# A change to a kernel

A Trainium2 kernel in raw Bass. Each change is traced through the code before it is run; then its result is given, and at the end why.

## The inputs

From the reference program:

~~~python
kernel_name = 'mk_decoder_postln_d1_seqx_r4_0bc2cd'
~~~

The reference program's inputs, by name, type and shape:

~~~text
x: float32 [32, 112, 256]
ctx_1024: float32 [32, 375, 256]
mask_BxS2_bf1: bool [32, 375]
L0_attn_W_in: float32 [256, 256]
L0_attn_Kx: float32 [128, 1, 3]
L0_attn_Kz: float32 [128, 1, 3]
L0_attn_W_xproj: float32 [32, 128]
L0_attn_W_dt: float32 [128, 16]
L0_attn_b_dt: float32 [128]
L0_attn_A_log: float32 [128, 8]
L0_attn_D: float32 [128]
L0_attn_W_out: float32 [256, 256]
L0_xattn_Wq: float32 [256, 1024]
L0_xattn_Wk: float32 [256, 1024]
L0_xattn_Wv: float32 [256, 1024]
L0_xattn_Wo: float32 [1024, 256]
L0_xattn_inv_temp: float32 [16]
L0_ffn_Wr: float32 [256, 8]
L0_ffn_br: float32 [8]
L0_ffn_W1: float32 [8, 256, 1024]
L0_ffn_b1: float32 [8, 1024]
L0_ffn_W2: float32 [8, 1024, 256]
L0_ffn_b2: float32 [8, 256]
~~~

## The kernel

This version passes the check below. Parts that the changes do not touch are left out, as marked.

~~~python
from contextlib import ExitStack
import concourse.bass as bass
from concourse import mybir
F32 = mybir.dt.float32
BF16 = mybir.dt.bfloat16
I32 = mybir.dt.int32
U8 = mybir.dt.uint8
ALU = mybir.AluOpType
ACT = mybir.ActivationFunctionType
AX_X = mybir.AxisListType.X
B, T, C = 32, 112, 256
S2 = 375
KC = C // 128
INNER, NSTATE, RANK, TAPS = 128, 8, 16, 3
# ... lines 15 to 20 stand in the diff
SC, NSC = 125, 3
TOPK = 32
E = 8
N = B * T
HID = 1024
HM = HID // 128
CAP = N * 2 // E
NT = CAP // 128
HALF = CAP // 2
CX = C + 2
TB = -(-KC * NT // 4)
NOWHERE = 1 << 20
SEL_STEP, VAL_STEP, COUNT_STEP = 14, 15, 19
GONE = -3e38
LN_EPS = 1e-5
CLIP_LO, CLIP_HI = 1e-4, 1.0
SOFTPLUS_CAP = 10.0
def wait_apart(eng, met, *waits):
    waits = [(sem, value if isinstance(value, int) else eng.to_reg(value)) for sem, value in waits]
    eng.wait_ge(met, 1)
    for sem, value in waits:
        eng.wait_ge(sem, value)
def decoder_kernel(nc, out, ins):
    ctx = ExitStack()
    with ctx:
        def sb(name, shape, dt=F32):
            return ctx.enter_context(nc.sbuf_tensor(name, shape, dt))
        xres = sb("xres", [T, B + 1, CX])
        ident_sb = sb("ident_sb", [128, 128])
        logits = sb("logits", [T, B, E])
# ... lines 51 to 62 stand in the diff
            return ctx.enter_context(nc.sbuf_tensor("m_" + name, shape, dt))
        def ps(name, shape, dt=F32):
            return ctx.enter_context(nc.psum_tensor("m_" + name, shape, dt))
        def sem(name):
# ... lines 67 to 92 stand in the diff
        mv = sb("mv", [T, GB, 2])
        veps = sb("veps", [T, GB])
# ... lines 95 to 309 stand in the diff
        def sb(name, shape, dt=F32):
            return ctx.enter_context(nc.sbuf_tensor("x_" + name, shape, dt))
        def ps(name, shape, dt=F32):
            return ctx.enter_context(nc.psum_tensor("x_" + name, shape, dt))
        def sem(name):
            return ctx.enter_context(nc.semaphore("x_" + name))
        wq = sb("wq", [128, KC, INNERX])
        wk = sb("wk", [128, KC, INNERX])
        wv = sb("wv", [128, KC, INNERX])
        wo = sb("wo", [128, PAIRS, C])
        wr = sb("wr", [128, KC, E])
        br_sb = sb("br_sb", [T, E])
# ... lines 322 to 326 left out
        xT = sb("xT_att", [128, KC, T])
# ... lines 328 to 342 left out
        summed = sb("summed_att", [T, C])
        stats = sb("stats_att", [T, 6])
        mv = sb("mv_att", [T, 2])
        veps = sb("veps_att", [T, 1])
        rstd = sb("rstd_att", [T, 1])
# ... lines 348 to 353 left out
        o_ps = ps("o_ps", [T, 2, 512])
        w_ps = ps("w_ps", [128, 2, 512])
        loaded = sem("att_loaded")
# ... lines 357 to 359 left out
        half_done = sem("att_half_done")
# ... lines 361 to 364 left out
        nmax_done, exp_done, kept_done, p_done = sem("nmax_done"), sem("exp_done"), sem("kept_done"), sem("p_done")
# ... lines 366 to 368 left out
        sum_done, stats_done, mv_done = sem("sum_done"), sem("stats_done_att"), sem("mv_done_att")
        veps_done, rstd_done, x2_done = sem("veps_done_att"), sem("rstd_done_att"), sem("x2_done")
        x2T_done, x2T_copied = sem("x2T_done"), sem("x2T_copied")
        stage_done, x2_kept = sem("stage_done"), sem("x2_kept")
        lg_done, lg_copied = sem("lg_done"), sem("lg_copied")
        LOADS = 16 * 9
        scale = float(DH) ** -0.5
        def run(eng, batch, lead_in, lead_out):
            lead_in((0, 0, 0))
            batch((0, 0, 0), (1, 0, 1), False, True)
            with eng.Fori(0, B // 2 - 1) as i:
                batch((2 * i + 1, i, 1), (2 * i + 2, i + 1, 0), True, True)
                batch((2 * i + 2, i + 1, 0), (2 * i + 3, i + 1, 1), True, True)
            batch((B - 1, B // 2 - 1, 1), (B, B // 2, 0), True, False)
            lead_out((B - 1, B // 2 - 1, 1))
        block = ctx.enter_context(nc.Block())
        @block.sync
        def _(sp):
            sp.dma_start(mask_u8[:], mask).then_inc(loaded, 16)
            sp.dma_start(wq[:], Wq.rearrange("(k p) e -> p k e", p=128)).then_inc(loaded, 16)
            sp.dma_start(temp[:], inv_temp.rearrange("(a h) -> a h", a=1).to_broadcast([128, H])).then_inc(loaded, 16)
            sp.dma_start(wk[:], Wk.rearrange("(k p) e -> p k e", p=128)).then_inc(loaded, 16)
            sp.dma_start(pick[:], mask_pick).then_inc(loaded, 16)
            sp.dma_start(wv[:], Wv.rearrange("(k p) e -> p k e", p=128)).then_inc(loaded, 16)
            sp.dma_start(wo[:], Wo.rearrange("(k p) e -> p k e", p=128)).then_inc(loaded, 16)
            sp.dma_start(wr[:], Wr.rearrange("(k p) e -> p k e", p=128)).then_inc(loaded, 16)
            sp.dma_start(br_sb[:], br.rearrange("(a h) -> a h", a=1).to_broadcast([T, E])).then_inc(loaded, 16)
            src = ctxT.rearrange("b (k p) s -> b p k s", p=128)
            for b in range(2):
                sp.dma_start(ctx_sb[b][:], src[b]).then_inc(ctx_loaded[b], 16)
            with sp.Fori(0, B // 2 - 1) as i:
                for p in range(2):
                    sp.wait_ge(loaded, LOADS)
                    sp.wait_ge(v_done, (2 * i + p) * PAIRS + PAIRS)
                    sp.dma_start(ctx_sb[p][:], src[bass.ds(2 * i + p + 2, 1)].rearrange("b p k s -> p (b k) s")).then_inc(
                        ctx_loaded[p], 16)
# ... lines 405 to 574 left out
        def _(act):
# ... lines 576 to 594 left out
            def prob_copy(b, p, hh):
                n, _, _ = b
# ... lines 597 to 601 left out
            def score_copy(b, p, hh):
                n, _, _ = b
# ... lines 604 to 608 left out
            def exps(b, p, hh):
                n, _, _ = b
                h = 2 * p + hh
                act.wait_ge(nmax_done, n * H + h + 1)
                if not (isinstance(n, int) and n == 0 and h < 4):
                    act.wait_ge(pT_done, n * H + (h - 3))
                act.activation(prob[:, h % 4, :], s_sb[:, h % 4, :], ACT.Exp, bias=nmax[:, h % 4:h % 4 + 1], scale=scale,
                               accum_out=full_sum[:, h:h + 1]).then_inc(exp_done, 1)
            def out_copy(b, half):
                n, _, _ = b
                act.wait_ge(oT_done, n * 2 + half + 1)
                if not (isinstance(n, int) and n == 0):
                    act.wait_ge(wo_done, n)
                act.activation(oT[:, 4 * half:4 * half + 4, :].rearrange("p q t -> p (q t)"), w_ps[:, 1, 0:4 * T],
                               ACT.Copy).then_inc(oT_copied, 1)
# ... lines 624 to 630 stand in the diff
            def lead_in(b):
                x_copy(0)
                for p in range(PAIRS):
                    keys_queries(b, p)
                    if p > 1:
                        values(b, p - 2)
                x_copy(1)
                score_copy(b, 0, 0)
# ... lines 639 to 691 left out
            def norm(n):
                pool.wait_ge(veps_done, n + 1)
                pool.tensor_tensor(rstd[:], veps[:], neghalf[:], ALU.pow).then_inc(rstd_done, 1)
# ... lines 695 to 744 left out
        def _(dve):
            def half_out(b, half, part):
                n, _, _ = b
# ... lines 748 to 764 left out
            def residual(b, part):
                n, _, _ = b
                xr = xres[:, bass.ds(n, 1), 0:C].rearrange("p b c -> p (b c)")
                if part == 0:
                    dve.wait_ge(wo_done, n + 1)
                    dve.tensor_tensor(summed[:], w_ps[0:T, 1, 0:C], xr, ALU.add).then_inc(sum_done, 1)
                if part == 1:
                    dve.wait_ge(sum_done, n + 1)
                    dve.bn_stats(stats[:], summed[:]).then_inc(stats_done, 1)
                if part == 2:
                    dve.wait_ge(wq_done, 1)
                    dve.wait_ge(stats_done, n + 1)
                    dve.bn_aggr(mv[:], stats[:]).then_inc(mv_done, 1)
                if part == 3:
                    dve.wait_ge(mv_done, n + 1)
# ... lines 780 to 787 stand in the diff
                dve.wait_ge(lg_done, n + 1)
                dve.tensor_tensor(logits[:, bass.ds(n, 1), :].rearrange("p b e -> p (b e)"), w_ps[0:T, 1, 0:E], br_sb[:],
                                  ALU.add).then_inc(lg_copied, 1)
            def before(b):
                return (b[0] - 1, None, None)
            def lead_in(b):
                dve.memset(v[:, :, :, DH:DH + 1], 1.0)
                dve.memset(mask_bias[:], 0.0).then_inc(masked, 1)
                dve.wait_ge(masked, 1)
                dve.wait_ge(loaded, LOADS)
                dve.tensor_scalar(mask_bias[0:B, :], mask_u8[:], 1.0, 1e30, ALU.subtract, ALU.mult).then_inc(masked, 1)
                for k in range(KC):
                    w = wq[:, k, :].rearrange("p (h d) -> p h d", h=H)
                    last = dve.tensor_tensor(w, w, temp[:].unsqueeze(2).to_broadcast([128, H, DH]), ALU.mult)
                last.then_inc(wq_done, 1)
            def batch(b, nb, has_prev, has_next):
                n = b[0]
                for j in range(PAIRS):
                    for r in range(TOPK // 8):
                        for hh in range(2):
                            h = 2 * j + hh
                            src = s_sb[:, h % 4, :] if r == 0 else work[:, hh, :]
# ... lines 810 to 842 left out
def expert_phase(nc, xres, logits, ident_sb, lower, W1, b1T, W2, b2, fin, xg, out):
    ctx = ExitStack()
    with ctx:
        def sb(name, shape, dt=F32):
            return ctx.enter_context(nc.sbuf_tensor("e_" + name, shape, dt))
        def ps(name, shape, dt=F32):
            return ctx.enter_context(nc.psum_tensor("e_" + name, shape, dt))
        def sem(name):
            return ctx.enter_context(nc.semaphore("e_" + name))
# ... lines 852 to 858 left out
        sel = sb("sel", [T, B, E], BF16)
# ... lines 860 to 878 left out
        ysum = sb("ysum_e", [128, 2, C])
        yrow = [sb(f"yrow{i}", [128, NT, C]) for i in range(2)]
        part = [sb(f"part{i}", [T, 2, GB, C]) for i in range(2)]
        stats = sb("stats_e", [T, GB, 6])
        mv = sb("mv_e", [T, GB, 2])
        veps = sb("veps_e", [T, GB])
        rstd = sb("rstd_e", [T, GB])
        neghalf = sb("neghalf_e", [T, GB])
        t_ps = ps("t_ps", [128, 2, 512])
        h_ps = ps("h_ps_e", [128, 4, 512])
        y_ps = ps("y_ps", [128, 2, 512])
# ... lines 890 to 892 left out
        exp_done = sem("gate_exp_done")
# ... lines 894 to 899 left out
        h_done, h_copied = sem("h_done_e"), sem("h_copied")
        y_done, y_added, y_scaled = sem("y_done_e"), sem("y_added"), sem("y_scaled")
# ... lines 902 to 904 left out
        stats_done, mv_done, veps_done, rstd_done = sem("stats_done_e"), sem("mv_done_e"), sem("veps_done_e"), sem("rstd_done_e")
        norm_done = sem("norm_done_e")
        o_sent = [sem(f"o_sent{i}") for i in range(2)]
        block = ctx.enter_context(nc.Block())
# ... lines 909 to 1058 left out
        def _(dve):
# ... lines 1060 to 1063 left out
            def step(ins):
                ins.then_inc(d, 1)
                n[0] += 1
                dve.wait_ge(d, n[0])
# ... lines 1068 to 1131 left out
            for g in range(GROUPS):
                pt = part[g % 2]
                xr = xres[:, g * GB:(g + 1) * GB, 0:C]
# ... lines 1135 to 1137 left out
                dve.tensor_tensor(pt[:, 0], pt[:, 0], xr, ALU.add).then_inc(add2_done, 1)
                dve.wait_ge(add2_done, g + 1)
                for b in range(GB):
                    last = dve.bn_stats(stats[:, b, :], pt[:, 0, b, :])
                last.then_inc(stats_done, 1)
                dve.wait_ge(stats_done, g + 1)
                for b in range(GB):
                    last = dve.bn_aggr(mv[:, b, :], stats[:, b, :])
                last.then_inc(mv_done, 1)
                dve.wait_ge(mv_done, g + 1)
                dve.tensor_scalar(veps[:], mv[:, :, 1], LN_EPS, None, ALU.add).then_inc(veps_done, 1)
                dve.wait_ge(rstd_done, g + 1)
# ... lines 1150 to 1175 stand in the diff
    from concourse import bacc
    from concourse.bass_utils import run_bass_kernel_spmd
    a = {k: np.asarray(v) for k, v in inputs.items()}
    tri = np.triu(np.ones((T, T)), 1)
# ... lines 1180 to 1188 stand in the diff
        "W_inT": a["L0_attn_W_in"].T,
        "Kx": a["L0_attn_Kx"],
        "Kz": a["L0_attn_Kz"],
        "W_xprojT": a["L0_attn_W_xproj"].T,
        "W_dtT": a["L0_attn_W_dt"].T,
        "b_dt": a["L0_attn_b_dt"],
        "A_log": a["L0_attn_A_log"],
        "D": a["L0_attn_D"],
        "W_outT": a["L0_attn_W_out"].T,
        "ctxT": a["ctx_1024"].transpose(0, 2, 1),
        "mask": a["mask_BxS2_bf1"].view(np.uint8),
# ... lines 1200 to 1216 left out
    feeds, ins = {}, {}
    for name, value in arrays.items():
        value = np.ascontiguousarray(value)
        feeds[f"in_{name}"] = value
        ins[name] = nc.dram_tensor(f"in_{name}", value.shape, mybir.dt.from_np(value.dtype), kind="ExternalInput").ap()
# ... lines 1222 to 1225 left out
~~~

## The check

Each version is built for the chip and then run in the instruction-level simulator with its race detector on. The run must end, and the outputs must be finite and agree with the reference within bounds. A version can fail by a data race, a semaphore race, a deadlock, NaN or inf, wrong values, a read of memory that it has not written, or a refusal by the build. The simulator fills memory that was never written with NaN and refuses most reads of bytes that still belong to an earlier tile.

## Change 1, to the kernel above

~~~diff
--- before.py
+++ after.py
@@ -15,6 +15,8 @@
 GB = 4
 GROUPS = B // GB
 GT = GB * T
+DT_AT, BC_AT, BC_ROWS = 32, (0, 64, 96), 112
+BLANK_ROWS = 8
 H, DH = 16, 64
 INNERX = H * DH
 PAIRS = H // 2
@@ -51,12 +53,11 @@
         fin = nc.dram_tensor("fin", [2 * N, C], F32).ap()
         xg = nc.dram_tensor("xg", [E * CAP, CX], F32).ap()
         state_space_phase(nc, xres, ident_sb, ins["xT"], ins["x"], ins["W_inT"], ins["Kx"], ins["Kz"], ins["W_xprojT"],
-                          ins["W_dtT"], ins["b_dt"], ins["A_log"], ins["D"], ins["W_outT"], ins["rows_sel"], ins["ident"])
-        clear_phase(nc, fin, xg)
+                          ins["W_dtT"], ins["b_dt"], ins["A_log"], ins["D"], ins["W_outT"], ins["rows_sel"], ins["ident"], fin, xg)
         attention_phase(nc, xres, logits, ident_sb, ins["ctxT"], ins["mask"], ins["mask_pick"], ins["Wq"], ins["Wk"], ins["Wv"],
                         ins["Wo"], ins["inv_temp"], ins["Wr"], ins["br"])
         expert_phase(nc, xres, logits, ident_sb, ins["lower"], ins["W1"], ins["b1T"], ins["W2"], ins["b2"], fin, xg, out)
-def state_space_phase(nc, xres, ident_sb, xT, x, W_inT, Kx, Kz, W_xprojT, W_dtT, b_dt, A_log, D, W_outT, rows_sel, ident):
+def state_space_phase(nc, xres, ident_sb, xT, x, W_inT, Kx, Kz, W_xprojT, W_dtT, b_dt, A_log, D, W_outT, rows_sel, ident, fin, xg):
     ctx = ExitStack()
     with ctx:
         def sb(name, shape, dt=F32):
@@ -67,26 +68,30 @@
             return ctx.enter_context(nc.semaphore("m_" + name))
         w_in = sb("w_in", [128, KC, 2 * INNER])
         w_xp = sb("w_xp", [INNER, RANK + 2 * NSTATE])
-        w_dt = sb("w_dt", [RANK, INNER])
+        w_rep = sb("w_rep", [INNER, BC_ROWS])
+        w_dt = sb("w_dt", [DT_AT + RANK, INNER])
         w_out = sb("w_out", [INNER, 2, C])
         taps = sb("taps", [INNER, 2, TAPS])
         bdt = sb("bdt", [INNER, 1])
         skip = sb("skip", [INNER, 1])
+        dskip = sb("dskip", [INNER, INNER])
         alog = sb("alog", [INNER, NSTATE])
         aneg = sb("aneg", [INNER, NSTATE])
-        atmp = sb("atmp", [INNER, 3, NSTATE])
-        sel = sb("sel", [2 * NSTATE, 2 * NSTATE, 128])
-        bc_sign = sb("bc_sign", [2 * NSTATE, 1])
-        xt = sb("xt", [128, KC, GT])
+        atmp = sb("atmp", [INNER, 2, NSTATE])
+        sel = sb("sel", [BC_ROWS, 2 * NSTATE, 128], BF16)
+        bc_sign = sb("bc_sign", [BC_ROWS, 1])
+        blank = sb("blank", [128, BLANK_ROWS, CX])
+        xt = [sb(f"xt{i}", [128, KC, GT]) for i in range(2)]
         pad = sb("pad", [INNER, 2, GB, T + 2])
         conv = sb("conv", [INNER, 2, GT])
-        xz = sb("xz", [INNER, 2, GT])
-        dt_sb = sb("dt_sb", [RANK, GT])
-        bc_sb = sb("bc_sb", [2 * NSTATE, GT])
+        xz = [sb(f"xz{i}", [INNER, 2, GT]) for i in range(2)]
+        dt_sb = sb("dt_sb", [DT_AT + RANK, GT])
+        bc = sb("bc", [BC_ROWS, GT])
+        bc_rest = sb("bc_rest", [BC_ROWS, GT])
+        bc_parts = [sb(f"bc_parts{i}", [BC_ROWS, GT], BF16) for i in range(2)]
         dl = sb("dl", [INNER, 4, GT])
-        decay = sb("decay", [INNER, NSTATE, GT])
+        decay = [sb(f"decay{i}", [INNER, NSTATE, GT]) for i in range(2)]
         drive = sb("drive", [INNER, NSTATE, GT])
-        ysum = sb("ysum", [INNER, GT])
         y = sb("y", [INNER, GT])
         stats = sb("stats", [T, GB, 6])
         summed = sb("summed", [T, GB, C])
@@ -95,215 +100,384 @@
         rstd = sb("rstd", [T, GB])
         neghalf = sb("neghalf", [T, GB])
         h_ps = ps("h_ps", [128, 2, 512])
-        p_ps = ps("p_ps", [128, 2, 512])
-        row_ps = ps("row_ps", [128, 4, 512])
+        p_ps = ps("p_ps", [128, 512])
+        row_ps = ps("row_ps", [128, 2, 512])
+        y_ps = ps("y_ps", [128, 512])
+        o_ps = ps("o_ps", [T, 2, 512])
         loaded = sem("weights_loaded")
-        x_loaded = sem("x_loaded")
-        ready = sem("setup_ready")
-        a_step = sem("a_step")
-        half_done = sem("half_done")
-        h_done = sem("h_done")
-        pad_done = sem("pad_done")
-        taps_done = sem("taps_done")
-        conv_done = sem("conv_done")
-        xz_done = sem("xz_done")
-        proj_done = sem("proj_done")
-        dtbc_done = sem("dtbc_done")
-        draw_done = sem("draw_done")
-        dcap_done = sem("dcap_done")
-        exp_done = sem("exp_done")
-        log_done = sem("log_done")
-        um_done = sem("um_done")
-        dfix_done = sem("dfix_done")
-        dsum_done = sem("dsum_done")
-        delta_done = sem("delta_done")
-        decay_done = sem("decay_done")
-        row_done = sem("row_done")
-        row_used = sem("row_used")
-        clip_done = sem("clip_done")
-        drive_done = sem("drive_done")
-        starts_done = sem("starts_done")
-        scan_done = sem("scan_done")
-        reduce_done = sem("reduce_done")
-        y_done = sem("y_done")
-        out_done = sem("out_done")
-        res_done = sem("res_done")
-        stats_done = sem("stats_done")
-        mv_done = sem("mv_done")
-        veps_done = sem("veps_done")
-        rstd_done = sem("rstd_done")
-        norm_done = sem("norm_done")
-        LOADS = 14
+        x_loaded = [sem(f"x_loaded{i}") for i in range(2)]
+        ready, a_step, half_done, set_done = sem("setup_ready"), sem("a_step"), sem("half_done"), sem("set_done")
+        blank_done, cleared = sem("blank_done"), sem("cleared")
+        h_done, pad_done, taps_done, conv_done = sem("h_done"), sem("pad_done"), sem("taps_done"), sem("conv_done")
+        xz_done, proj_done, bc_done, dt_done = sem("xz_done"), sem("proj_done"), sem("bc_done"), sem("dt_done")
+        part_done, rest_done, split_done = sem("part_done"), sem("rest_done"), sem("split_done")
+        draw_done, dcap_done, exp_done, log_done = sem("draw_done"), sem("dcap_done"), sem("exp_done"), sem("log_done")
+        um_done, dfix_done, dsum_done, delta_done = sem("um_done"), sem("dfix_done"), sem("dsum_done"), sem("delta_done")
+        decay_done, row_done, row_used = sem("decay_done"), sem("row_done"), sem("row_used")
+        clip_done, drive_done, starts_done, scan_done = sem("clip_done"), sem("drive_done"), sem("starts_done"), sem("scan_done")
+        ysum_done, y_done, out_done, res_done = sem("ysum_done"), sem("y_done"), sem("out_done"), sem("res_done")
+        stats_done, mv_done, veps_done = sem("stats_done"), sem("mv_done"), sem("veps_done")
+        rstd_done, norm_done = sem("rstd_done"), sem("norm_done")
+        LOADS = 16 * 11
+        NR = 2 * NSTATE
+        def run(eng, project, step, finish):
+            project((0, 0, 0))
+            step((0, 0, 0), (1, 0, 1))
+            with eng.Fori(0, GROUPS // 2 - 1) as i:
+                step((2 * i + 1, i, 1), (2 * i + 2, i + 1, 0))
+                step((2 * i + 2, i + 1, 0), (2 * i + 3, i + 1, 1))
+            step((GROUPS - 1, GROUPS // 2 - 1, 1), None)
+            finish((GROUPS - 1, GROUPS // 2 - 1, 1))
+        def is_first(k, below=1):
+            return isinstance(k, int) and k < below
         block = ctx.enter_context(nc.Block())
         @block.sync
         def _(sp):
+            def load(k, q):
+                xt_src = xT.rearrange("(k p) n -> p k n", p=128)
+                x_src = x.rearrange("b t c -> t b c")
+                if isinstance(k, int):
+                    sp.dma_start(xt[q][:], xt_src[:, :, k * GT:(k + 1) * GT]).then_inc(x_loaded[q], 16)
+                    sp.dma_start(xres[:, k * GB:(k + 1) * GB, 0:C], x_src[:, k * GB:(k + 1) * GB, :]).then_inc(x_loaded[q], 16)
+                else:
+                    sp.dma_start(xt[q][:], xt_src[:, :, bass.ds(k * GT, GT)]).then_inc(x_loaded[q], 16)
+                    sp.dma_start(xres[:, bass.ds(k * GB, GB), 0:C], x_src[:, bass.ds(k * GB, GB), :]).then_inc(x_loaded[q], 16)
             sp.dma_start(w_in[:], W_inT.rearrange("(k p) e -> p k e", p=128)).then_inc(loaded, 16)
-            sp.dma_start(w_xp[:], W_xprojT).then_inc(loaded, 16)
-            sp.dma_start(w_dt[:], W_dtT).then_inc(loaded, 16)
-            sp.dma_start(w_out[:], W_outT.rearrange("(k p) e -> p k e", p=128)).then_inc(loaded, 16)
+            load(0, 0)
             sp.dma_start(taps[:, 0, :], Kx.rearrange("c a k -> c (a k)")).then_inc(loaded, 16)
             sp.dma_start(taps[:, 1, :], Kz.rearrange("c a k -> c (a k)")).then_inc(loaded, 16)
+            sp.dma_start(w_xp[:], W_xprojT).then_inc(loaded, 16)
+            sp.dma_start(w_dt[DT_AT:DT_AT + RANK, :], W_dtT).then_inc(loaded, 16)
             sp.dma_start(bdt[:], b_dt.rearrange("(c a) -> c a", a=1)).then_inc(loaded, 16)
             sp.dma_start(skip[:], D.rearrange("(c a) -> c a", a=1)).then_inc(loaded, 16)
             sp.dma_start(alog[:], A_log).then_inc(loaded, 16)
+            sp.dma_start(ident_sb[:], ident).then_inc(loaded, 16)
             sp.dma_start(sel[:], rows_sel).then_inc(loaded, 16)
-            sp.dma_start(ident_sb[:], ident).then_inc(loaded, 16)
-            with sp.Fori(0, GROUPS) as g:
-                sp.wait_ge(loaded, 16 * 11)
-                sp.wait_ge(h_done, g)
-                sp.wait_ge(x_loaded, 32 * g)
-                sp.dma_start(xt[:], xT.rearrange("(k p) n -> p k n", p=128)[:, :, bass.ds(g * GT, GT)]).then_inc(x_loaded, 16)
-                sp.dma_start(xres[:, bass.ds(g * GB, GB), 0:C], x.rearrange("b t c -> t b c")[:, bass.ds(g * GB, GB), :]).then_inc(x_loaded, 16)
+            sp.dma_start(w_out[:], W_outT.rearrange("(k p) e -> p k e", p=128)).then_inc(loaded, 16)
+            load(1, 1)
+            sp.wait_ge(blank_done, 2)
+            n = 0
+            for i in range(E * CAP // (128 * BLANK_ROWS)):
+                sp.dma_start(xg.rearrange("(i p r) c -> i p r c", p=128, r=BLANK_ROWS)[i], blank[:]).then_inc(cleared, 16)
+                n += 1
+            for i in range(2 * N // (128 * BLANK_ROWS)):
+                sp.dma_start(fin.rearrange("(i p r) c -> i p r c", p=128, r=BLANK_ROWS)[i], blank[:, :, 0:C]).then_inc(cleared, 16)
+                n += 1
+            with sp.Fori(0, GROUPS // 2 - 1) as i:
+                for q in range(2):
+                    sp.wait_ge(loaded, LOADS)
+                    sp.wait_ge(h_done, 2 * i + q + 1)
+                    load(2 * i + q + 2, q)
+            sp.wait_ge(cleared, 16 * n)
         @block.tensor
         def _(pe):
-            pe.wait_ge(loaded, 16 * 11)
-            with pe.Fori(0, GROUPS) as g:
-                pe.wait_ge(x_loaded, 32 * (g + 1))
-                pe.wait_ge(dcap_done, g)
+            def h_product(k, half_k, q):
+                pe.wait_ge(x_loaded[q], 32 * (half_k + 1))
+                if not is_first(k):
+                    pe.wait_ge(pad_done, 2 * k)
+                    pe.wait_ge(dcap_done, k)
                 for half in range(2):
-                    for k in range(KC):
-                        mm = pe.matmul(h_ps[:, half, 0:GT], w_in[:, k, half * INNER:(half + 1) * INNER], xt[:, k, :],
-                                       start=(k == 0), stop=(k == KC - 1))
+                    for c in range(KC):
+                        mm = pe.matmul(h_ps[:, half, 0:GT], w_in[:, c, half * INNER:(half + 1) * INNER], xt[q][:, c, :],
+                                       start=(c == 0), stop=(c == KC - 1))
                 mm.then_inc(h_done, 1)
-                pe.wait_ge(xz_done, g + 1)
-                pe.wait_ge(res_done, g)
-                pe.matmul(p_ps[0:RANK, 0, 0:GT], w_xp[:, 0:RANK], xz[:, 0, :], start=True, stop=True)
-                pe.matmul(p_ps[0:2 * NSTATE, 1, 0:GT], w_xp[:, RANK:], xz[:, 0, :], start=True, stop=True).then_inc(proj_done, 1)
-                pe.wait_ge(dtbc_done, g + 1)
-                pe.matmul(h_ps[:, 0, 0:GT], w_dt[:], dt_sb[:], start=True, stop=True).then_inc(draw_done, 1)
-                for r in range(2 * NSTATE):
-                    n = g * (2 * NSTATE) + (r - 4)
-                    if r >= 4:
-                        pe.wait_ge(row_used, n + 1)
-                    else:
-                        pe.wait_ge(row_used, g * (2 * NSTATE))
-                    pe.matmul(row_ps[:, r % 4, 0:GT], sel[:, r, :], bc_sb[:], start=True, stop=True).then_inc(row_done, 1)
-                pe.wait_ge(y_done, g + 1)
+            def low_rank(k, q):
+                pe.wait_ge(xz_done, 2 * k + 1)
+                if not is_first(k):
+                    pe.wait_ge(dt_done, k)
+                pe.matmul(p_ps[0:BC_ROWS, 0:GT], w_rep[:], xz[q][:, 0, :], start=True, stop=True).then_inc(proj_done, 1)
+            def raw_delta(k):
+                pe.wait_ge(dt_done, k + 1)
+                pe.matmul(h_ps[:, 0, 0:GT], w_dt[DT_AT:DT_AT + RANK, :], dt_sb[DT_AT:DT_AT + RANK, :],
+                          start=True, stop=True).then_inc(draw_done, 1)
+            def row(k, q, r):
+                if not (is_first(k) and r < 2):
+                    pe.wait_ge(row_used, k * NR + (r - 1))
+                pe.matmul(row_ps[:, r % 2, 0:GT], sel[:, r, :], bc_parts[q][:], start=True, stop=True).then_inc(row_done, 1)
+            def out_product(k, q):
+                pe.wait_ge(y_done, k + 1)
+                if not is_first(k):
+                    pe.wait_ge(res_done, k)
                 for b in range(GB):
                     at = slice((b % 2) * C, (b % 2 + 1) * C)
-                    pe.matmul(p_ps[0:T, b // 2, at], y[:, b * T:(b + 1) * T], w_out[:, 0, :], start=True, stop=False)
-                    mm = pe.matmul(p_ps[0:T, b // 2, at], xz[:, 1, b * T:(b + 1) * T], w_out[:, 1, :], start=False, stop=True)
+                    pe.matmul(o_ps[:, b // 2, at], y[:, b * T:(b + 1) * T], w_out[:, 0, :], start=True, stop=False)
+                    mm = pe.matmul(o_ps[:, b // 2, at], xz[q][:, 1, b * T:(b + 1) * T], w_out[:, 1, :], start=False, stop=True)
                 mm.then_inc(out_done, 1)
+            def project(a):
+                k, half_k, q = a
+                pe.wait_ge(loaded, LOADS)
+                h_product(k, half_k, q)
+                pe.wait_ge(ready, 1)
+                low_rank(k, q)
+                raw_delta(k)
+            def step(a, nx):
+                k, _, q = a
+                pe.wait_ge(split_done, k + 1)
+                row(k, q, 0)
+                row(k, q, 1)
+                if nx:
+                    h_product(*nx)
+                for r in range(2, NSTATE):
+                    row(k, q, r)
+                if not is_first(k):
+                    out_product(k - 1, 1 - q)
+                row(k, q, NSTATE)
+                row(k, q, NSTATE + 1)
+                if nx:
+                    low_rank(nx[0], nx[2])
+                    raw_delta(nx[0])
+                if not is_first(k):
+                    pe.wait_ge(y_done, k)
+                pe.matmul(y_ps[:, 0:GT], dskip[:], xz[q][:, 0, :], start=True, stop=False)
+                for s in range(NSTATE):
+                    pe.wait_ge(row_used, k * NR + NSTATE + s + 1)
+                    mm = pe.matmul(y_ps[:, 0:GT], ident_sb[:], drive[:, s, :], start=False, stop=(s == NSTATE - 1))
+                    if s + 2 < NSTATE:
+                        row(k, q, NSTATE + s + 2)
+                mm.then_inc(ysum_done, 1)
+            def finish(a):
+                out_product(a[0], a[2])
+            run(pe, project, step, finish)
         @block.scalar
         def _(act):
-            act.wait_ge(loaded, 16 * 11)
-            act.activation(atmp[:, 0, :], alog[:], ACT.Abs).then_inc(a_step, 1)
-            act.wait_ge(a_step, 1)
-            act.activation(atmp[:, 0, :], atmp[:, 0, :], ACT.Exp, scale=-1.0).then_inc(a_step, 1)
-            act.wait_ge(a_step, 2)
-            act.activation(atmp[:, 0, :], atmp[:, 0, :], ACT.Ln, bias=1.0).then_inc(a_step, 1)
-            act.wait_ge(ready, 1)
-            with act.Fori(0, GROUPS) as g:
-                act.wait_ge(h_done, g + 1)
-                act.wait_ge(conv_done, 2 * g)
+            def pad_copy(k):
+                act.wait_ge(h_done, k + 1)
+                if not is_first(k):
+                    act.wait_ge(conv_done, 2 * k)
                 for half in range(2):
                     act.activation(pad[:, half, :, 1:T + 1], h_ps[:, half, 0:GT].rearrange("p (b t) -> p b t", b=GB),
                                    ACT.Copy).then_inc(pad_done, 1)
-                act.wait_ge(out_done, g)
+            def silu(k, q):
+                if not is_first(k, 2):
+                    act.wait_ge(out_done, k - 1)
                 for half in range(2):
-                    act.wait_ge(conv_done, 2 * g + half + 1)
-                    act.activation(xz[:, half, :], conv[:, half, :], ACT.Silu).then_inc(xz_done, 1) if half else \
-                        act.activation(xz[:, half, :], conv[:, half, :], ACT.Silu)
-                act.wait_ge(proj_done, g + 1)
-                act.activation(bc_sb[:], p_ps[0:2 * NSTATE, 1, 0:GT], ACT.Tanh, scale=bc_sign[:, 0:1])
-                act.activation(dt_sb[:], p_ps[0:RANK, 0, 0:GT], ACT.Copy).then_inc(dtbc_done, 1)
-                act.wait_ge(dcap_done, g + 1)
+                    act.wait_ge(conv_done, 2 * k + half + 1)
+                    act.activation(xz[q][:, half, :], conv[:, half, :], ACT.Silu).then_inc(xz_done, 1)
+            def low_rank(k):
+                act.wait_ge(proj_done, k + 1)
+                if not is_first(k):
+                    act.wait_ge(split_done, k)
+                act.activation(bc[:], p_ps[0:BC_ROWS, 0:GT], ACT.Tanh, scale=bc_sign[:, 0:1]).then_inc(bc_done, 1)
+                act.activation(dt_sb[DT_AT:DT_AT + RANK, :], p_ps[DT_AT:DT_AT + RANK, 0:GT], ACT.Copy).then_inc(dt_done, 1)
+            def soft(k):
+                act.wait_ge(dcap_done, k + 1)
                 act.activation(dl[:, 1, :], dl[:, 0, :], ACT.Exp).then_inc(exp_done, 1)
-                act.wait_ge(exp_done, g + 1)
+                act.wait_ge(exp_done, k + 1)
                 act.activation(dl[:, 2, :], dl[:, 1, :], ACT.Ln, bias=1.0).then_inc(log_done, 1)
-                act.wait_ge(delta_done, g + 1)
+            def decays(k, q):
+                act.wait_ge(delta_done, k + 1)
+                if not is_first(k, 2):
+                    act.wait_ge(scan_done, k - 1)
                 for s in range(NSTATE):
-                    last = act.activation(decay[:, s, :], dl[:, 0, :], ACT.Exp, scale=aneg[:, s:s + 1])
+                    last = act.activation(decay[q][:, s, :], dl[:, 0, :], ACT.Exp, scale=aneg[:, s:s + 1])
                 last.then_inc(decay_done, 1)
+            def y_copy(k):
+                act.wait_ge(ysum_done, k + 1)
+                if not is_first(k):
+                    act.wait_ge(out_done, k)
+                act.activation(y[:], y_ps[:, 0:GT], ACT.Copy).then_inc(y_done, 1)
+            def project(a):
+                k, _, q = a
+                act.wait_ge(loaded, LOADS)
+                act.activation(atmp[:, 0, :], alog[:], ACT.Abs).then_inc(a_step, 1)
+                act.wait_ge(a_step, 1)
+                act.activation(atmp[:, 0, :], atmp[:, 0, :], ACT.Exp, scale=-1.0).then_inc(a_step, 1)
+                act.wait_ge(a_step, 2)
+                act.activation(atmp[:, 0, :], atmp[:, 0, :], ACT.Ln, bias=1.0).then_inc(a_step, 1)
+                act.wait_ge(set_done, 1)
+                pad_copy(k)
+                silu(k, q)
+                act.wait_ge(ready, 1)
+                low_rank(k)
+                soft(k)
+                decays(k, q)
+            def step(a, nx):
+                k, _, q = a
+                if not is_first(k):
+                    y_copy(k - 1)
+                if nx:
+                    pad_copy(nx[0])
+                    silu(nx[0], nx[2])
+                    low_rank(nx[0])
+                    soft(nx[0])
+                    decays(nx[0], nx[2])
+            def finish(a):
+                y_copy(a[0])
+            run(act, project, step, finish)
         @block.gpsimd
         def _(pool):
             pool.memset(neghalf[:], -0.5).then_inc(half_done, 1)
             pool.wait_ge(half_done, 1)
-            with pool.Fori(0, GROUPS) as g:
-                pool.wait_ge(veps_done, g + 1)
+            def split(k, q):
+                mid, low = BC_AT[1], BC_AT[2]
+                waits = [(bc_done, k + 1)]
+                if not is_first(k, 2):
+                    waits.append((row_done, (k - 1) * NR))
+                wait_apart(pool, half_done, *waits)
+                pool.tensor_copy(bc_parts[q][:], bc[:]).then_inc(part_done, 1)
+                pool.wait_ge(part_done, 2 * k + 1)
+                pool.tensor_tensor(bc_rest[mid:, :], bc[mid:, :], bc_parts[q][mid:, :], ALU.subtract).then_inc(rest_done, 1)
+                wait_apart(pool, half_done, (rest_done, 2 * k + 1))
+                pool.tensor_copy(bc_parts[q][mid:, :], bc_rest[mid:, :]).then_inc(part_done, 1)
+                pool.wait_ge(part_done, 2 * k + 2)
+                pool.tensor_tensor(bc_rest[low:, :], bc_rest[low:, :], bc_parts[q][low:, :], ALU.subtract).then_inc(rest_done, 1)
+                wait_apart(pool, half_done, (rest_done, 2 * k + 2))
+                pool.tensor_copy(bc_parts[q][low:, :], bc_rest[low:, :]).then_inc(split_done, 1)
+            def power(k):
+                pool.wait_ge(veps_done, k + 1)
                 pool.tensor_tensor(rstd[:], veps[:], neghalf[:], ALU.pow).then_inc(rstd_done, 1)
+            def project(a):
+                split(a[0], a[2])
+            def step(a, nx):
+                if not is_first(a[0]):
+                    power(a[0] - 1)
+                if nx:
+                    split(nx[0], nx[2])
+            def finish(a):
+                power(a[0])
+            run(pool, project, step, finish)
         @block.vector
         def _(dve):
-            dve.memset(pad[:], 0.0)
-            dve.memset(xres[:, B, :], 0.0)
-            dve.memset(bc_sign[:], 1.0).then_inc(starts_done, 1)
-            dve.wait_ge(starts_done, 1)
-            dve.memset(bc_sign[0:NSTATE, :], -1.0)
-            dve.wait_ge(a_step, 3)
-            dve.wait_ge(loaded, 16 * 11)
-            dve.scalar_tensor_tensor(atmp[:, 1, :], alog[:], 0.0, atmp[:, 0, :], ALU.max, ALU.add).then_inc(starts_done, 1)
-            dve.wait_ge(starts_done, 2)
-            dve.tensor_scalar(aneg[:], atmp[:, 1, :], 1e-4, -1.0, ALU.add, ALU.mult).then_inc(ready, 1)
-            with dve.Fori(0, GROUPS) as g:
+            def convolve(k):
                 for tap in range(TAPS):
                     for half in range(2):
                         src = pad[:, half, :, tap:tap + T]
                         dst = conv[:, half, :].rearrange("p (b t) -> p b t", b=GB)
-                        k = taps[:, half, tap:tap + 1]
+                        w = taps[:, half, tap:tap + 1]
                         if tap == 0:
-                            dve.wait_ge(pad_done, 2 * g + half + 1)
-                            dve.tensor_scalar(dst, src, k, None, ALU.mult).then_inc(taps_done, 1)
+                            dve.wait_ge(pad_done, 2 * k + half + 1)
+                            if not is_first(k):
+                                dve.wait_ge(xz_done, 2 * k + (half - 1))
+                            dve.tensor_scalar(dst, src, w, None, ALU.mult).then_inc(taps_done, 1)
                         else:
-                            dve.wait_ge(taps_done, g * 4 + (tap - 1) * 2 + half + 1)
-                            dve.scalar_tensor_tensor(dst, src, k, dst, ALU.mult, ALU.add).then_inc(
+                            dve.wait_ge(taps_done, k * 4 + (tap - 1) * 2 + half + 1)
+                            dve.scalar_tensor_tensor(dst, src, w, dst, ALU.mult, ALU.add).then_inc(
                                 taps_done if tap == 1 else conv_done, 1)
-                dve.wait_ge(draw_done, g + 1)
-                dve.wait_ge(decay_done, g)
-                dve.tensor_scalar(dl[:, 0, :], h_ps[:, 0, 0:GT], bdt[:, 0:1], SOFTPLUS_CAP, ALU.add, ALU.min).then_inc(dcap_done, 1)
-                dve.wait_ge(exp_done, g + 1)
-                dve.tensor_scalar(dl[:, 3, :], dl[:, 1, :], 1.0, -1.0, ALU.add, ALU.add).then_inc(um_done, 1)
-                dve.wait_ge(um_done, g + 1)
-                dve.tensor_tensor(dl[:, 3, :], dl[:, 1, :], dl[:, 3, :], ALU.subtract).then_inc(dfix_done, 1)
-                dve.wait_ge(dfix_done, g + 1)
-                dve.wait_ge(log_done, g + 1)
-                dve.tensor_tensor(dl[:, 3, :], dl[:, 2, :], dl[:, 3, :], ALU.add).then_inc(dsum_done, 1)
-                dve.wait_ge(dsum_done, g + 1)
-                dve.tensor_scalar(dl[:, 0, :], dl[:, 3, :], CLIP_LO, CLIP_HI, ALU.max, ALU.min).then_inc(delta_done, 1)
+            def delta(k, part):
+                if part == 0:
+                    dve.wait_ge(draw_done, k + 1)
+                    if not is_first(k):
+                        dve.wait_ge(decay_done, k)
+                    dve.tensor_scalar(dl[:, 0, :], h_ps[:, 0, 0:GT], bdt[:, 0:1], SOFTPLUS_CAP, ALU.add, ALU.min).then_inc(dcap_done, 1)
+                if part == 1:
+                    dve.wait_ge(exp_done, k + 1)
+                    dve.tensor_scalar(dl[:, 3, :], dl[:, 1, :], 1.0, -1.0, ALU.add, ALU.add).then_inc(um_done, 1)
+                if part == 2:
+                    dve.wait_ge(um_done, k + 1)
+                    dve.tensor_tensor(dl[:, 3, :], dl[:, 1, :], dl[:, 3, :], ALU.subtract).then_inc(dfix_done, 1)
+                if part == 3:
+                    dve.wait_ge(dfix_done, k + 1)
+                    dve.wait_ge(log_done, k + 1)
+                    dve.tensor_tensor(dl[:, 3, :], dl[:, 2, :], dl[:, 3, :], ALU.add).then_inc(dsum_done, 1)
+                if part == 4:
+                    dve.wait_ge(dsum_done, k + 1)
+                    dve.tensor_scalar(dl[:, 0, :], dl[:, 3, :], CLIP_LO, CLIP_HI, ALU.max, ALU.min).then_inc(delta_done, 1)
+            def norm(k, part):
+                if part == 0:
+                    dve.wait_ge(out_done, k + 1)
+                    if not is_first(k):
+                        dve.wait_ge(norm_done, k)
+                    for h in range(2):
+                        if isinstance(k, int):
+                            xr = xres[:, k * GB + 2 * h:k * GB + 2 * h + 2, 0:C]
+                        else:
+                            xr = xres[:, bass.ds(k * GB + 2 * h, 2), 0:C]
+                        last = dve.tensor_tensor(summed[:, 2 * h:2 * h + 2, :], o_ps[:, h, :].rearrange("p (b c) -> p b c", b=2),
+                                                 xr, ALU.add)
+                    last.then_inc(res_done, 1)
+                if part == 1:
+                    dve.wait_ge(res_done, k + 1)
+                    for b in range(GB):
+                        last = dve.bn_stats(stats[:, b, :], summed[:, b, :])
+                    last.then_inc(stats_done, 1)
+                if part == 2:
+                    wait_apart(dve, ready, (stats_done, k + 1))
+                    for b in range(GB):
+                        last = dve.bn_aggr(mv[:, b, :], stats[:, b, :])
+                    last.then_inc(mv_done, 1)
+                if part == 3:
+                    dve.wait_ge(mv_done, k + 1)
+                    dve.tensor_scalar(veps[:], mv[:, :, 1], LN_EPS, None, ALU.add).then_inc(veps_done, 1)
+                if part == 4:
+                    dve.wait_ge(rstd_done, k + 1)
+                    for b in range(GB):
+                        if isinstance(k, int):
+                            xr = xres[:, k * GB + b, 0:C]
+                        else:
+                            xr = xres[:, bass.ds(k * GB + b, 1), 0:C].rearrange("p b c -> p (b c)")
+                        last = dve.tensor_scalar(xr, summed[:, b, :], mv[:, b, 0:1], rstd[:, b:b + 1], ALU.subtract, ALU.mult)
+                    last.then_inc(norm_done, 1)
+            def project(a):
+                k, _, q = a
+                dve.memset(pad[:], 0.0).then_inc(set_done, 1)
+                dve.memset(blank[:], 0.0).then_inc(blank_done, 1)
+                dve.memset(xres[:, B, :], 0.0)
+                dve.memset(w_rep[:], 0.0)
+                dve.memset(bc_sign[:], 1.0).then_inc(set_done, 1)
+                dve.wait_ge(blank_done, 1)
+                dve.memset(blank[:, :, C + 1:CX].bitcast(I32), NOWHERE).then_inc(blank_done, 1)
+                dve.wait_ge(set_done, 2)
+                dve.wait_ge(loaded, LOADS)
+                for at in BC_AT:
+                    dve.memset(bc_sign[at:at + NSTATE, :], -1.0)
+                    dve.tensor_copy(w_rep[:, at:at + NR], w_xp[:, RANK:])
+                dve.tensor_copy(w_rep[:, DT_AT:DT_AT + RANK], w_xp[:, 0:RANK])
+                dve.tensor_scalar(dskip[:], ident_sb[:], skip[:, 0:1], None, ALU.mult)
+                dve.wait_ge(a_step, 3)
+                dve.scalar_tensor_tensor(atmp[:, 1, :], alog[:], 0.0, atmp[:, 0, :], ALU.max, ALU.add).then_inc(set_done, 1)
+                dve.wait_ge(set_done, 3)
+                dve.tensor_scalar(aneg[:], atmp[:, 1, :], 1e-4, -1.0, ALU.add, ALU.mult).then_inc(ready, 1)
+                convolve(k)
+                for part in range(5):
+                    delta(k, part)
+            def step(a, nx):
+                k, _, q = a
+                dve.wait_ge(decay_done, k + 1)
+                dve.tensor_scalar(decay[q][:], decay[q][:], CLIP_LO, CLIP_HI, ALU.max, ALU.min).then_inc(clip_done, 1)
                 for s in range(NSTATE):
-                    dve.wait_ge(row_done, g * (2 * NSTATE) + s + 1)
-                    dve.tensor_tensor(drive[:, s, :], row_ps[:, s % 4, 0:GT], xz[:, 0, :], ALU.mult).then_inc(row_used, 1)
-                dve.wait_ge(decay_done, g + 1)
-                dve.tensor_scalar(decay[:], decay[:], CLIP_LO, CLIP_HI, ALU.max, ALU.min).then_inc(clip_done, 1)
-                dve.wait_ge(clip_done, g + 1)
-                dve.wait_ge(row_used, g * (2 * NSTATE) + NSTATE)
-                dve.scalar_tensor_tensor(drive[:], decay[:], 1.0, drive[:], ALU.subtract, ALU.mult).then_inc(drive_done, 1)
-                dve.wait_ge(drive_done, g + 1)
-                dve.memset(decay[:].rearrange("p s (b t) -> p s b t", b=GB)[:, :, :, 0:1], 0.0).then_inc(starts_done, 1)
-                dve.wait_ge(starts_done, g + 3)
-                dve.tensor_tensor_scan(drive[:].rearrange("p s t -> p (s t)"), decay[:].rearrange("p s t -> p (s t)"),
+                    dve.wait_ge(row_done, k * NR + s + 1)
+                    if s == 0 and not is_first(k):
+                        dve.wait_ge(ysum_done, k)
+                    dve.tensor_tensor(drive[:, s, :], row_ps[:, s % 2, 0:GT], xz[q][:, 0, :], ALU.mult).then_inc(row_used, 1)
+                if nx:
+                    convolve(nx[0])
+                if not is_first(k):
+                    norm(k - 1, 0)
+                dve.wait_ge(clip_done, k + 1)
+                dve.wait_ge(row_used, k * NR + NSTATE)
+                dve.scalar_tensor_tensor(drive[:], decay[q][:], 1.0, drive[:], ALU.subtract, ALU.mult).then_inc(drive_done, 1)
+                if not is_first(k):
+                    norm(k - 1, 1)
+                dve.wait_ge(drive_done, k + 1)
+                dve.memset(decay[q][:].rearrange("p s (b t) -> p s b t", b=GB)[:, :, :, 0:1], 0.0).then_inc(starts_done, 1)
+                if not is_first(k):
+                    norm(k - 1, 2)
+                if nx:
+                    delta(nx[0], 0)
+                dve.wait_ge(starts_done, k + 1)
+                dve.tensor_tensor_scan(drive[:].rearrange("p s t -> p (s t)"), decay[q][:].rearrange("p s t -> p (s t)"),
                                        drive[:].rearrange("p s t -> p (s t)"), 0.0, ALU.mult, ALU.add).then_inc(scan_done, 1)
-                dve.wait_ge(scan_done, g + 1)
+                if not is_first(k):
+                    norm(k - 1, 3)
+                if nx:
+                    delta(nx[0], 1)
+                    delta(nx[0], 2)
                 for s in range(NSTATE):
-                    dve.wait_ge(row_done, g * (2 * NSTATE) + NSTATE + s + 1)
-                    dve.tensor_tensor(drive[:, s, :], row_ps[:, s % 4, 0:GT], drive[:, s, :], ALU.mult).then_inc(row_used, 1)
-                dve.wait_ge(row_used, (g + 1) * (2 * NSTATE))
-                dve.tensor_reduce(ysum[:], drive[:].rearrange("p s t -> p t s"), AX_X, ALU.add).then_inc(reduce_done, 1)
-                dve.wait_ge(reduce_done, g + 1)
-                dve.scalar_tensor_tensor(y[:], xz[:, 0, :], skip[:, 0:1], ysum[:], ALU.mult, ALU.add).then_inc(y_done, 1)
-                dve.wait_ge(out_done, g + 1)
-                dve.wait_ge(x_loaded, 32 * (g + 1))
-                for h in range(2):
-                    xr = xres[:, bass.ds(g * GB + 2 * h, 2), 0:C]
-                    last = dve.tensor_tensor(summed[:, 2 * h:2 * h + 2, :], p_ps[0:T, h, :].rearrange("p (b c) -> p b c", b=2),
-                                             xr, ALU.add)
-                last.then_inc(res_done, 1)
-                dve.wait_ge(res_done, g + 1)
-                for b in range(GB):
-                    last = dve.bn_stats(stats[:, b, :], summed[:, b, :])
-                last.then_inc(stats_done, 1)
-                dve.wait_ge(ready, 1)
-                dve.wait_ge(stats_done, g + 1)
-                for b in range(GB):
-                    last = dve.bn_aggr(mv[:, b, :], stats[:, b, :])
-                last.then_inc(mv_done, 1)
-                dve.wait_ge(mv_done, g + 1)
-                dve.tensor_scalar(veps[:], mv[:, :, 1], LN_EPS, None, ALU.add).then_inc(veps_done, 1)
-                dve.wait_ge(rstd_done, g + 1)
-                for b in range(GB):
-                    xr = xres[:, bass.ds(g * GB + b, 1), 0:C].rearrange("p b c -> p (b c)")
-                    last = dve.tensor_scalar(xr, summed[:, b, :], mv[:, b, 0:1], rstd[:, b:b + 1], ALU.subtract, ALU.mult)
-                last.then_inc(norm_done, 1)
-            dve.wait_ge(norm_done, GROUPS)
+                    dve.wait_ge(row_done, k * NR + NSTATE + s + 1)
+                    if s == 0:
+                        dve.wait_ge(scan_done, k + 1)
+                    dve.tensor_tensor(drive[:, s, :], row_ps[:, s % 2, 0:GT], drive[:, s, :], ALU.mult).then_inc(row_used, 1)
+                    if s == 2 and nx:
+                        delta(nx[0], 3)
+                    if s == 3 and nx:
+                        delta(nx[0], 4)
+                if not is_first(k):
+                    norm(k - 1, 4)
+            def finish(a):
+                for part in range(5):
+                    norm(a[0], part)
+                dve.wait_ge(norm_done, GROUPS)
+            run(dve, project, step, finish)
 def attention_phase(nc, xres, logits, ident_sb, ctxT, mask, mask_pick, Wq, Wk, Wv, Wo, inv_temp, Wr, br):
     ctx = ExitStack()
     with ctx:
@@ -624,7 +798,6 @@
             def x2_copy(b):
                 n, _, _ = b
                 act.wait_ge(x2T_done, n + 1)
-                act.wait_ge(lg_done, n)
                 act.activation(x2T[:].rearrange("p k t -> p (k t)"), w_ps[:, 1, 0:KC * T], ACT.Copy).then_inc(x2T_copied, 1)
             def before(b):
                 return (b[0] - 1, None, None)
@@ -780,8 +953,6 @@
                     dve.tensor_scalar(veps[:], mv[:, 1:2], LN_EPS, None, ALU.add).then_inc(veps_done, 1)
                 if part == 4:
                     dve.wait_ge(rstd_done, n + 1)
-                    dve.wait_ge(x2T_done, n)
-                    dve.wait_ge(x2_kept, n)
                     dve.tensor_scalar(x2[:], summed[:], mv[:, 0:1], rstd[:, 0:1], ALU.subtract, ALU.mult).then_inc(x2_done, 1)
             def logit_copy(b):
                 n, _, _ = b
@@ -1150,26 +1321,6 @@
                 for b in range(GB):
                     last = dve.tensor_scalar(pt[:, 0, b, :], pt[:, 0, b, :], mv[:, b, 0:1], rstd[:, b:b + 1], ALU.subtract, ALU.mult)
                 last.then_inc(norm_done, 1)
-def clear_phase(nc, fin, xg):
-    R = 8
-    with nc.sbuf_tensor("blank", [128, R, CX], F32) as blank, nc.semaphore("blank_done") as blank_done, \
-            nc.semaphore("cleared") as cleared, nc.Block() as block:
-        @block.vector
-        def _(dve):
-            dve.memset(blank[:], 0.0).then_inc(blank_done, 1)
-            dve.wait_ge(blank_done, 1)
-            dve.memset(blank[:, :, C + 1:CX].bitcast(I32), NOWHERE).then_inc(blank_done, 1)
-        @block.sync
-        def _(sp):
-            sp.wait_ge(blank_done, 2)
-            n = 0
-            for i in range(E * CAP // (128 * R)):
-                sp.dma_start(xg.rearrange("(i p r) c -> i p r c", p=128, r=R)[i], blank[:]).then_inc(cleared, 16)
-                n += 1
-            for i in range(2 * N // (128 * R)):
-                sp.dma_start(fin.rearrange("(i p r) c -> i p r c", p=128, r=R)[i], blank[:, :, 0:C]).then_inc(cleared, 16)
-                n += 1
-            sp.wait_ge(cleared, 16 * n)
 def kernel(**inputs):
     import ml_dtypes
     import numpy as np
@@ -1180,9 +1331,10 @@
     pick_rows = np.zeros((128, B, T), ml_dtypes.bfloat16)
     for b in range(B):
         pick_rows[b, b] = 1
-    spread = np.zeros((2 * NSTATE, 2 * NSTATE, 128), np.float32)
-    for r in range(2 * NSTATE):
-        spread[r, r] = 1
+    spread = np.zeros((BC_ROWS, 2 * NSTATE, 128), ml_dtypes.bfloat16)
+    for at in BC_AT:
+        for r in range(2 * NSTATE):
+            spread[at + r, r] = 1
     arrays = {
         "x": a["x"],
         "xT": a["x"].reshape(N, C).T,
~~~

### Trace

1. The hunks, in order.
- Constants: `DT_AT` 32, `BC_AT` (0, 64, 96), `BC_ROWS` 112, `BLANK_ROWS` 8.
- `clear_phase` call dropped; `fin`, `xg` passed to the state-space phase.
- SBUF: new `w_rep`, `dskip`, `blank`, `bc`, `bc_rest`, `bc_parts[2]`; `xt`, `xz`, `decay` doubled; `sel` in bf16.
- PSUM: `p_ps` 1 bank, `row_ps` 2, new `y_ps` 1, `o_ps` 2. All five engine programs become a pipeline over k = 0..7, q = k % 2.
- Attention: `lg_done` wait removed from `x2_copy`.
- Attention: `x2T_done` and `x2_kept` waits removed from `residual` part 4.
- `clear_phase` deleted.
- Host `spread` becomes [112, 16, 128] bf16.

2. Space. PSUM is 2+1+2+1+2 = 8 banks of 8. SBUF per partition: `xres` 34056, `decay` 28672, `drive` 14336, `blank` 8256, three of 7168, the rest about 33000. That is near 140 KB, far below 208 KiB.

3. Loads. Eleven DMAs increment `loaded`, 176 = `LOADS`. `load(k, q)` adds 32 to `x_loaded[q]`. PE waits 32 for k=0 and 1, 64 for k=2, 128 for k=7. Can load 2 fill the count of load 0? SP first waits `h_done >= 1`, which PE raises after its own `x_loaded[0] >= 32` wait. The same wait frees `xt[q]`. DVE's read of `xres` follows `out_done`, raised by PE after that wait.

4. Clearing. CAP = 896; 7168/1024 = 7 DMAs for `xg` and 7 for `fin`. `blank_done` 1, 2 and the final `cleared >= 224` wait are carried over from the deleted block.

5. Setup. `set_done` counts the `pad` memset (1), the `bc_sign` memset (2), `atmp` (3). ACT waits 1 before `pad_copy`. DVE waits 2 before rewriting `bc_sign` and `w_rep`. `ready` is last in DVE's FIFO setup, and PE and ACT wait for it before `low_rank`. Only rows 32:48 of `w_dt` and `dt_sb` are written, and only those are read.

6. Operands. Partition starts are 0, 32, 64, 96. `raw_delta` has both operands at partition 32. GpSimd touches SBUF only. The `row` matmul is bf16 by bf16 with K=112. The `sel` DMA is bf16 to bf16, so there is no cast on SP. No DVE instruction has two PSUM inputs.

7. Values. `w_rep` is zero except columns 0:16, 64:80, 96:112 (B and C) and 32:48 (dt). All 112 rows of `bc` are written and finite. `split` leaves the high part in rows 0:16, the first remainder in 64:80, the second in 96:112. `sel` sums the three and is zero on the dt rows. `y_ps` = diag(skip)·xz + Σ drive equals the old `y`. Its group has one `start=True`; the interleaved `row` starts hit other banks.

8. `row_ps`. Row r reuses the bank of row r−2, whose read raises `row_used` to 16k+r−1, the value awaited. k=0, r=2 waits 1; k=1, r=0 waits 15; k=7, r=15 waits 126. Writer and reader stay on different banks.

9. `split`. `part_done` and `rest_done` rise by 2 per group; waits 2k+1 and 2k+2 sit between each dependent Pool pair; the Trainium skill, GPSIMD Engine Reference, demands such a wait where a Pool instruction reads partitions that a different core wrote in the preceding one. `bc_parts[q]` at k=2 waits `row_done >= 16`, the end of group 0's rows. `bc` and `bc_rest` are covered by ACT's `split_done >= k` followed by `bc_done`.

10. Other reuse.
- `xz[q]`: `silu(2)` waits `out_done >= 1`, raised by `out_product(0)`; DVE's reads precede it through `row_used`.
- `conv`: `xz_done` 2k−1 and 2k are the two silus of k−1.
- `h_ps`: `pad_done >= 2k`, `dcap_done >= k`; `raw_delta` follows `xz_done`, hence both pad copies.
- `p_ps`: `dt_done >= k`, raised behind the Tanh in ACT's FIFO.
- `dt_sb`: `proj_done` k+1 comes from a matmul after `raw_delta(k-1)`; the Trainium skill, PSUM — Partial Sum Buffer, says matmuls complete in program order.
- `decay[q]`: `scan_done >= k-1`. `drive`: `ysum_done >= k`. `y_ps`: `y_done >= k`. `y`: `out_done >= k`. `o_ps`: `res_done >= k`. `summed`: `norm_done >= k`.
- `dl[:,0]`: `decay_done >= k`, then `exp_done` before part 4. `rstd`: `veps_done` k+1 follows the `norm_done >= k` wait.
Each count matches its producer.

11. Is there a cycle? Step k=1: PE needs `split_done` 2 (Pool, step 0), issues rows 0 and 1, then `h_product(2)` needs `dcap_done` 2 (DVE, step 0). DVE consumes rows 0..7, then `convolve(2)` needs `pad_done` 5, which ACT gives after `y_copy(0)` (`ysum_done` 1, step 0). `norm(0,0)` needs `out_done` 1, which PE issues after row 7. `delta(2,0)` needs `draw_done` 3: PE passes rows 8 and 9 (`row_used` 23, 24, already raised), ACT runs `silu(2)` and `low_rank(2)` with `split_done` 2. Pool's `power(0)` waits `veps_done` 1, raised after the scan, and `split(2)` is needed only in step 2. At k=7, `finish` runs `y_copy(7)`, `out_product(7)`, norm, `power(7)`, and `norm_done` reaches 8. No cycle appears.

12. Removed `lg_done` wait. It guarded `x2T` against the logits matmul of n−1. `x2T_done >= n+1` remains and comes from a transpose into `w_ps[:, 1]`. With in-order matmul completion it covers the read if the logits matmul of n−1 is issued first. The PE order is in lines left out.

13. Removed waits on `x2`. `x2T_done >= n` is implied if `logit_copy(n-1)`, with `lg_done >= n`, stands before part 4 on DVE. `x2_kept` is implied if its producer lies on the chain to `rstd_done >= n+1`. Both producers and call orders are in lines left out.

14. Weighing. The rewritten phase shows no fault: counts, banks, first writes and values all close. Its riskiest new access is Pool's overwrite of `bc_parts[q]`, closed by `(row_done, (k - 1) * NR)` together with `bc_done`. What stays open is a possible data race on `x2` from step 13, which the printed lines neither show nor exclude, and below it a build refusal. No failure is certain on the printed lines, so the forecast is a pass with moderate confidence.

Verdict before the run: it passes the check (chance of passing: 56 in 100).

### Result

The version passed the check.

## Why change 1 passed

A near version failed with a data race:

~~~text
RaceCondition: Single-core race (core 0)
WRITE(m_summed) without proper synchronization with prior op READ(m_summed) which is DVE instruction #366, but this WRITE is only synchronized with DVE instructions through #365.
Prior Instruction I-1308 : DVE TensorScalarPtr wait:S[m_rstd_done]>=7 out=[dt.float32@xres_set+6192:[[8514, 112], [1, 256]]] in=[dt.float32@m_summed_set:[[1024, 112], [1, 256]], dt.float32@m_mv_set:[[8, 112], [1, 1]], dt.float32@m_rstd_set:[[4, 112], [1, 1]]] op0=AluOpType.subtract reverse0=False op1=AluOpType.mult reverse1=False apply_transpose=False is_tensor_scalar_addr=False is_scalar_tensor_tensor=False is_tensor_tensor_scan=False negate_second_output=False 
[cut]
~~~

From that version to this one:

~~~diff
--- before.py
+++ after.py
@@ -311,15 +311,16 @@
             def split(k, q):
                 mid, low = BC_AT[1], BC_AT[2]
-                pool.wait_ge(bc_done, k + 1)
+                waits = [(bc_done, k + 1)]
                 if not is_first(k, 2):
-                    pool.wait_ge(row_done, (k - 1) * NR)
+                    waits.append((row_done, (k - 1) * NR))
+                wait_apart(pool, half_done, *waits)
                 pool.tensor_copy(bc_parts[q][:], bc[:]).then_inc(part_done, 1)
                 pool.wait_ge(part_done, 2 * k + 1)
                 pool.tensor_tensor(bc_rest[mid:, :], bc[mid:, :], bc_parts[q][mid:, :], ALU.subtract).then_inc(rest_done, 1)
-                pool.wait_ge(rest_done, 2 * k + 1)
+                wait_apart(pool, half_done, (rest_done, 2 * k + 1))
                 pool.tensor_copy(bc_parts[q][mid:, :], bc_rest[mid:, :]).then_inc(part_done, 1)
                 pool.wait_ge(part_done, 2 * k + 2)
                 pool.tensor_tensor(bc_rest[low:, :], bc_rest[low:, :], bc_parts[q][low:, :], ALU.subtract).then_inc(rest_done, 1)
-                pool.wait_ge(rest_done, 2 * k + 2)
+                wait_apart(pool, half_done, (rest_done, 2 * k + 2))
                 pool.tensor_copy(bc_parts[q][low:, :], bc_rest[low:, :]).then_inc(split_done, 1)
             def power(k):
@@ -375,4 +376,6 @@
                 if part == 0:
                     dve.wait_ge(out_done, k + 1)
+                    if not is_first(k):
+                        dve.wait_ge(norm_done, k)
                     for h in range(2):
                         if isinstance(k, int):
~~~

The easiest place to break was the reuse of the single `summed` buffer on DVE. `norm(k, 4)` reads it in four `tensor_scalar` instructions, and the last one raises `norm_done`. The next `norm(k + 1, 0)` writes `summed` again.

In the loop a whole run of DVE work and waits stands between the two. At the end it does not: the step for k = 7 closes with `norm(6, 4)`, and `finish` opens at once with `norm(7, 0)`. The only other wait there is `out_done >= 8`, which comes from PE and does not cover that read.

The line that keeps it right is `dve.wait_ge(norm_done, k)`; at k = 7 it waits for 7, the increment of `norm(6, 4)`.

The near version lacked that wait. Its message names the pair: a write of `m_summed` against I-1308, a `TensorScalarPtr` with `wait:S[m_rstd_done]>=7`, which is `norm(6, 4)`, since k + 1 = 7. The write's own instruction is cut, but only part 0 of `norm` writes `summed` and only `norm(7, 0)` comes after `norm(6, 4)`, so it is a `tensor_tensor` of `norm(7, 0)`.

The rule comes from the message: queue order on DVE does not count as synchronization for a write after a read. The Trainium skill, VectorE: DVE Perf Modes, measures this hazard only for a read after a write; the effect on a chip is not run.

The trace in hindsight. Step 10 decided it with "`summed`: `norm_done >= k`", though step 14 named `bc_parts[q]` as the riskiest access instead. Step 2 holds: with the `xt` pair, the `xz` pair and `dl` as the three of 7168, the remaining buffers come to about 32000 bytes and the total to about 139000. Steps 12 and 13 rested on left-out lines. The pass settles, for the simulator, the open doubts about `x2`, `x2T` and a build refusal.

To carry over. When a phase is software-pipelined and a single buffer is reused across trips on one engine, check the seam between the last `step` and `finish`: a write that directly follows the previous trip's read on DVE needs a wait that covers that read, or an explicit drain.
